# A change to a kernel

A Trainium2 kernel in raw Bass. Each change is traced through the code before it is run; then its result is given, and at the end why.

## The inputs

The reference program's inputs, by name, type and shape:

~~~text
L0_attn_x: float32 [1, 4096, 256]
L0_attn_W_in: float32 [4384, 256]
L0_attn_b_in: float32 [4384]
L0_attn_conv_w: float32 [2304, 4]
L0_attn_dt_bias: float32 [32]
L0_attn_A_log: float32 [32]
L0_attn_D: float32 [32]
L0_attn_norm_w: float32 [2048]
L0_attn_W_out: float32 [256, 2048]
L0_attn_b_out: float32 [256]
L0_ffn_w_gate: float32 [16, 256]
L0_ffn_w1_e: float32 [16, 128, 256]
L0_ffn_w3_e: float32 [16, 128, 256]
L0_ffn_w2_e: float32 [16, 256, 128]
L0_ffn_w1_s: float32 [256, 256]
L0_ffn_w3_s: float32 [256, 256]
L0_ffn_w2_s: float32 [256, 256]
L1_attn_Wq: float32 [256, 256]
L1_attn_gq: float32 [256]
L1_attn_bq: float32 [256]
L1_attn_Wk: float32 [256, 256]
L1_attn_gk: float32 [256]
L1_attn_bk: float32 [256]
L1_attn_Wv: float32 [256, 256]
L1_attn_gv: float32 [256]
L1_attn_bv: float32 [256]
L1_attn_Wp: float32 [256, 256]
L1_attn_bp: float32 [256]
L1_ffn_Wg: float32 [8, 256]
L1_ffn_W1: float32 [8, 512, 256]
L1_ffn_W2: float32 [8, 512, 256]
L1_ffn_W3: float32 [8, 256, 512]
~~~

## The kernel

This version passes the check below. Parts that the changes do not touch are left out, as marked.

~~~python
import numpy as np
import concourse.bass as bass
from concourse import mybir
from contextlib import ExitStack
F32 = mybir.dt.float32
I32 = mybir.dt.int32
ALU = mybir.AluOpType
ACT = mybir.ActivationFunctionType
AX = mybir.AxisListType
ds = bass.ds
P = 128
S, D = 4096, 256
T = S // P
KD = D // P
LN_EPS = 1e-5
BIG = 4
GT = BIG * P
NG = T // BIG
H, HP, N = 32, 64, 128
INTER = H * HP
CH = INTER // P
CC = CH + 2
TAPS = 4
TB = 2
BLK = TB * P
NB = S // BLK
NQ = 4
HQ = H // NQ
CQ = CH // NQ
GW = HQ * HP
STEPS = TB * NQ
VB = 4
VW = P // VB
FAR = -1.0e30
SSD_EPS = 1e-5
# ... lines 36 to 41 stand in the diff
SM0 = E0 + H
N_LOADS = 7
HD = 16
BN_EPS = 1e-5
V_TH, SHARP = 1.0, 4.0
class Step:
# ... lines 48 to 53 left out
    def slot(self, ring):
        return self.n % ring
# ... lines 56 to 60 left out
def reached(eng, sem, step, ring=0, per=1):
# ... lines 62 to 64 left out
def landed(eng, sems, step, ring=0):
    at = step.back(ring)
    if at.n >= 0:
        eng.wait_ge(sems[at.slot(len(sems))], at.rounds(len(sems)) * 16 + 16)
class Chain:
    def __init__(self, eng, sem):
        self.eng, self.sem, self.count = eng, sem, 0
# ... lines 72 to 75 left out
def bcast(ap, n):
    return ap.unsqueeze(2).to_broadcast([ap.shape[0], ap.shape[1], n])
def middle(ap, n):
    return ap.unsqueeze(1).to_broadcast([ap.shape[0], n, ap.shape[1]])
def tokens(dram, t, n=1):
    return dram.rearrange("(t p) d -> p t d", p=P)[:, ds(t, n), :]
class Semaphores:
    def __init__(self, nc, lasting):
        self.nc, self.lasting, self.ctx, self.numbers = nc, lasting, ExitStack(), []
# ... lines 85 to 90 left out
    def __exit__(self, *_):
        with self.nc.Block() as block:
            @block.sync
            def _(sp):
                at = sorted(self.numbers)
                while at:
                    n = 1
                    while n < len(at) and at[n] == at[0] + n:
                        n += 1
                    sp.sem_clear(range(at[0], at[0] + n))
                    at = at[n:]
        self.ctx.close()
def constants(nc, top, sem):
    sb = lambda n, s, d=F32: top.enter_context(nc.sbuf_tensor(n, s, d))
# ... lines 105 to 107 left out
        "before": sb("before", [P, P]),
# ... lines 109 to 111 left out
    with nc.Block() as block:
        @block.gpsimd
        def _(pool):
            nc.gpsimd.memset(k["ident"][:], 0.0).then_inc(zeroed, 1)
            nc.gpsimd.memset(k["upto"][:], 1.0).then_inc(zeroed, 1)
            nc.gpsimd.memset(k["before"][:], 1.0).then_inc(zeroed, 1)
            nc.gpsimd.memset(k["ones"][:], 1.0).then_inc(zeroed, 1)
            pool.wait_ge(zeroed, 4)
            for name, op, fill in (("ident", ALU.not_equal, 1.0), ("upto", ALU.is_ge, 0.0),
                                   ("before", ALU.is_gt, 0.0)):
                nc.gpsimd.affine_select(out=k[name][:], in_=k[name][:], compare_op=op, fill=fill, base=0,
# ... lines 123 to 129 stand in the diff
    with ctx:
        known = stats is not None
        stats = stats if known else sb("stats", [P, T, 6])
# ... lines 133 to 139 left out
        s_xn, s_row = sem(tag + "xn_done"), [sem(f"{tag}rows_stored{n}") for n in range(4)]
        s_t, s_tc, s_p, s_pc, s_q, s_qc = (sem(tag + n) for n in (
            "transposed", "xnT_kept", "projected", "proj_kept", "proj_turned", "small_kept"))
        with nc.Block() as block:
            @block.sync
            def _(sp):
                if x_dram is not None:
                    for n in range(4):
                        sp.dma_start(xs[:, n * 8:n * 8 + 8, :], tokens(x_dram, n * 8, 8)).then_inc(s_x[n], 16)
                for load in loads:
                    load(sp)
                def step(s):
                    g = s.back(1)
                    if g.inside(NG):
                        reached(sp, s_xn, g)
                        sp.dma_start(tokens(rows, g.n * BIG, BIG), xn[:, g.slot(4)]).then_inc(s_row[g.slot(4)], 16)
                pipeline(NG, 1, step)
                for r in range(4):
                    sp.wait_ge(s_row[r], NG // 4 * 16)
            @block.vector
            def _(dve):
                if not known:
                    for n in range(4):
                        dve.wait_ge(s_x[n], 16)
                        for i in range(n * T // 16, (n + 1) * T // 16):
                            for u in range(4):
                                one = lambda a: a[:, ds(i * 4 + u, 1), :].rearrange("p a s -> p (a s)")
                                nc.vector.bn_stats(one(stats), one(xs)).then_inc(s_stats, 1)
# ... lines 168 to 179 left out
                def step(s):
                    if s.inside(NG):
                        reached(dve, s_t, s, 4)
                        landed(dve, s_row, s, 4)
                        for u in range(BIG):
                            t = s.n * BIG + u
                            one = lambda a: a[:, ds(t, 1)]
                            ins = nc.vector.tensor_scalar(xn[:, s.slot(4), u, :],
                                                          xs[:, ds(t, 1), :].rearrange("p a d -> p (a d)"),
# ... lines 189 to 191 left out
                    if q.inside(NG):
                        reached(dve, s_q, q)
                        nc.vector.tensor_copy(small[:, ds(q.n * BIG, BIG), :],
                                              q_ps[:].rearrange("p (t c) -> p t c", t=BIG)[:, :, 0:ns]).then_inc(s_qc, 1)
                pipeline(NG, 3, step)
# ... lines 197 to 202 stand in the diff
                    if g.inside(NG):
                        reached(act, s_t, g)
                        for c in range(KD):
                            ins = nc.scalar.activation(xnT[:, c, ds(g.n * GT, GT)], t_ps[g.slot(2)][c][:], ACT.Copy)
                        ins.then_inc(s_tc, 1)
                    p = s.back(2)
                    if p.inside(NG):
                        reached(act, s_q, p, 2)
                        reached(act, s_p, p)
                        nc.scalar.activation(proj[:, p.slot(2), :], p_ps[:], ACT.Copy).then_inc(s_pc, 1)
                pipeline(NG, 3, step)
            @block.tensor
            def _(pe):
                def step(s):
# ... lines 217 to 225 left out
                    if p.inside(NG):
                        reached(pe, s_pc, p, 1)
                        reached(pe, s_tc, p)
                        for c in range(KD):
                            ins = nc.tensor.matmul(p_ps[:], w_small[:, c, :], xnT[:, c, ds(p.n * GT, GT)],
# ... lines 231 to 233 left out
                    if q.inside(NG):
                        reached(pe, s_qc, q, 1)
                        reached(pe, s_pc, q)
                        for u in range(BIG):
                            ins = nc.tensor.transpose(q_ps[:, u * P:(u + 1) * P],
# ... lines 239 to 245 stand in the diff
    with ctx:
        sc, masked, sel, wgt, rank, pos, tmp = (sb(n, [P, T, e_n]) for n in (
            "sc", "masked", "sel", "wgt", "rank", "pos", "rtmp"))
        cmp = sb("cmp", [P, T, e_n, e_n])
        gs, grank, pair, gcmp = (sb(n, [P, T, GR0]) for n in ("gs", "grank", "pair", "gsel")) if groups else (None,) * 4
        gpc = sb("gcmp", [P, T, GR0, GR0]) if groups else None
        row = sb("row", [P, T])
        onesT = k["ones"][:, 0:T]
        incl = sb("incl", [P, T, e_n])
        cnt, ntf, endt, base = (sb(n, [P, e_n]) for n in ("cnt", "ntf", "endt", "base"))
        nti = sb("nti", [P, e_n], I32)
# ... lines 257 to 267 stand in the diff
        s_cz = sem(tag + "comparisons_zeroed")
        s_iota, s_pad, s_zero, s_zeroed = (sem(tag + n) for n in ("iotas", "pads", "filled", "table_filled"))
        W = T * e_n
        with nc.Block() as block:
            @block.scalar
            def _(act):
                if groups:
                    nc.scalar.activation(sc[:], small[:, :, 0:e_n], ACT.Sigmoid).then_inc(s_sc, 1)
                else:
                    nc.scalar.activation(sc[:], small[:, :, 0:e_n], ACT.Copy).then_inc(s_sc, 1)
                    act.wait_ge(s_e, 1)
                    nc.scalar.activation(wgt[:], tmp[:], ACT.Exp).then_inc(s_ex, 1)
                if extra:
                    extra["scalar"](act)
            @block.tensor
            def _(pe):
                pe.wait_ge(s_sel, 1)
                nc.tensor.matmul(within[:, 0:W], k["before"][:], sel[:].rearrange("p t e -> p (t e)"),
                                 start=True, stop=True)
                nc.tensor.matmul(totals[:, 0:W], k["ones"][:], sel[:].rearrange("p t e -> p (t e)"),
                                 start=True, stop=True).then_inc(s_pre, 1)
                if extra:
                    extra["tensor"](pe)
            @block.gpsimd
            def _(pool):
                for buf in (gpc, cmp) if groups else (cmp,):
                    nc.gpsimd.memset(buf[:], 0.0).then_inc(s_cz, 1)
# ... lines 295 to 311 stand in the diff
            def _(dve):
                link = Chain(dve, s_ch)
                v = nc.vector
                def ranks(dst, src, n, buf):
                    for e in range(n):
                        one = src[:, :, e:e + 1]
                        if e + 1 < n:
                            ins = v.tensor_tensor(buf[:, :, e + 1:, e], one.to_broadcast([P, T, n - 1 - e]), src[:, :, e + 1:], ALU.is_ge)
# ... lines 320 to 367 left out
                link(v.tensor_tensor_scan(endt[:], k["ones"][:, 0:e_n], ntf[:], 0.0, ALU.mult, ALU.add))
                link(v.tensor_tensor(base[:], endt[:], ntf[:], ALU.subtract))
                link(v.tensor_tensor(pos[:], incl[:], tot, ALU.subtract))
                link(v.tensor_tensor(pos[:], pos[:], within[:, 0:W].rearrange("p (t e) -> p t e", e=e_n), ALU.add))
                link(v.scalar_tensor_tensor(pos[:], middle(base[:], T), float(P), pos[:], ALU.mult, ALU.add))
                for q in range(k_n):
                    link(v.scalar_tensor_tensor(tmp[:], rank[:], float(q), pos[:], ALU.is_equal, ALU.mult))
                    link(v.tensor_reduce(posf[:, :, q], tmp[:], AX.X, ALU.add))
                    link(v.scalar_tensor_tensor(tmp[:], rank[:], float(q), wgt[:], ALU.is_equal, ALU.mult))
# ... lines 377 to 385 stand in the diff
                link(v.tensor_scalar(etab[:], ef[:], float(e_n - 1), None, ALU.min))
                if extra:
                    extra["vector"](dve)
def scatter_slots(pool, posi, pay, table, tiles, k_n, s_scat):
    for t in tiles:
        for q in range(k_n):
            pool.indirect_dma_start(table, bass.IndirectOffsetOnAxis(posi[:, t, q:q + 1], 0),
                                    pay[:, t, q, :], None).then_inc(s_scat, 16)
def decay_work(nc, ctx, sem, k, small, bias_dt, a_log, dt, tabs, acum_dram, eacum_dram, w_out, norm_col, s_weights, big):
    sb = lambda n, s, d=F32: ctx.enter_context(nc.sbuf_tensor(n, s, d))
    ps = lambda n: ctx.enter_context(nc.psum_tensor(n, [P, GT], F32))
# ... lines 397 to 411 left out
        link = Chain(pool, s_ch)
# ... lines 413 to 424 left out
        link = Chain(dve, s_rec)
# ... lines 426 to 440 left out
        link = Chain(dve, s_ch2)
# ... lines 442 to 449 left out
    def scalar(act):
# ... lines 451 to 463 left out
        nc.scalar.activation(tabs[:, :, 1:3, :].rearrange("p t a h -> p t (a h)"),
                             tabs[:, :, 1:3, :].rearrange("p t a h -> p t (a h)"), ACT.Exp).then_inc(s_exp, 1)
# ... lines 466 to 477 left out
    def sync(sp):
# ... lines 479 to 481 left out
        for b in range(1, VB):
            sp.dma_start(acum_dram.rearrange("t q b h l -> (t q) b h l")[:, b, :, 0:b * VW],
                         far[:, :, 0:b * VW].to_broadcast([P, HQ, b * VW])).then_inc(s_st, 16)
# ... lines 485 to 495 left out
class Events:
    def __init__(self, sem, per, base=0):
        self.sem, self.per, self.base = sem, per, base
    def wait(self, eng, i, n):
        value = i * self.per + n + self.base
# ... lines 501 to 503 left out
def slots(body):
    for n in range(NB * NQ + DEPTH):
        def at(lag):
            i, q = divmod(n - lag, NQ)
# ... lines 508 to 514 stand in the diff
    PW = BLK + OLD
    with ctx:
        cv = sb("cv", [P, 6, BLK])
# ... lines 518 to 527 left out
        y1 = sb("y1", [P, GW])
        hdd = sb("hdd", [P, 2, GW])
        state = sb("state", [P, INTER])
        sq = sb("sq", [P, 2, CQ, P])
        sqacc = sb("sqacc", [P, TB, CQ, P])
# ... lines 533 to 538 stand in the diff
        ev = lambda name, per, base=0: Events(sem("m_" + name), per, base)
        conv_of = lambda c: c + 2 if c < CH else c - CH
        chunk_of = lambda n: n - 2 if n >= 2 else CH + n
# ... lines 542 to 550 left out
        squared, summed = ev("squared", STEPS), ev("squares_summed", STEPS - TB)
        outd, mok = ev("out_done", STEPS), ev("mo_kept", 1)
        ss_done, ss_kept = ev("ss_done", 1), ev("ss_kept", 1)
# ... lines 554 to 560 stand in the diff
            first = [0, 1] if q == 0 else []
            own = [conv_of(q * CQ + c) for c in range(CQ)]
            soon = first + own[:2]
            return soon + [None] * (4 - len(soon)), own[2:]
# ... lines 565 to 574 stand in the diff
                        src = acum_dram[ds(i * TB + t, 1), q].rearrange("a b h l -> (a b) (h l)")
                        sp.dma_start(ar[:, s % 4].rearrange("p h l -> p (h l)"),
                                     src.unsqueeze(1).to_broadcast([VB, VW, HQ * P])).then_inc(s_ar[s % 4], 16)
# ... lines 578 to 584 left out
                slots(body)
                sp.wait_ge(s_mo, NB * 16 + 16)
# ... lines 587 to 592 stand in the diff
                    s = q * TB + t
                    pool.wait_ge(s_er[t], (i * NQ + q) * 16 + 16)
                    c_copied.wait(pool, i, 1)
                    g.tensor_tensor(er[:, t], er[:, t], middle(cT[:, t * P:(t + 1) * P], HQ), ALU.mult).then_inc(scaled.sem, 1)
                def weigh(i, q, t):
# ... lines 598 to 601 left out
                    g.tensor_tensor(hdd[:, s % 2].rearrange("p (h c) -> p h c", c=HP),
                                    hdt[:, q % 2, t].rearrange("p (h c) -> p h c", c=HP),
                                    bcast(tb[:, t, 0, q * HQ:(q + 1) * HQ], HP), ALU.mult).then_inc(hddd.sem, 1)
                def age(i, q, t):
# ... lines 606 to 609 left out
                    g.tensor_tensor(sv, sv, bcast(tb[:, t, 1, q * HQ:(q + 1) * HQ], HP), ALU.mult).then_inc(aged.sem, 1)
# ... lines 611 to 617 left out
                def body(w, u, v):
                    if w:
# ... lines 620 to 627 stand in the diff
                        scale(i, q, 0)
                        weigh(i, q, 0)
# ... lines 630 to 633 left out
                        add_squares(*v, 1)
                    if u:
# ... lines 636 to 642 stand in the diff
                act.wait_ge(s_bias, 1)
                def first_tap(i, n):
# ... lines 645 to 647 left out
                    a(cv[:, n % 6, :], hp[n % 2][:, OLD:PW], ACT.Identity, bias=bsum[:, c:c + 1],
                      scale=conv[:, c, OLD:TAPS]).then_inc(heva.sem, 1)
# ... lines 650 to 658 left out
                def gate(i, q, c):
# ... lines 660 to 663 left out
                    a(gT[:, q % 2 * CQ + c, :], gp[:, 0:BLK], ACT.Silu, bias=bias[:, cc:cc + 1]).then_inc(gkept.sem, 1)
# ... lines 665 to 674 left out
                def exps(i, q, t):
# ... lines 676 to 678 left out
                    for h in range(HQ):
                        row = ar[:, s % 4, h, :]
                        ins = a(row, row, ACT.Exp, bias=ta[:, t, q * HQ + h:q * HQ + h + 1])
                    ins.then_inc(exped.sem, 1)
                def body(w, u, v):
# ... lines 684 to 701 left out
                    if v and v[1] == NQ - 1:
# ... lines 703 to 705 left out
                        a(mo[:].rearrange("p t d -> p (t d)"), out_ps[:], ACT.Copy).then_inc(mok.sem, 1)
# ... lines 707 to 714 left out
            def _(dve):
# ... lines 716 to 814 left out
            def _(pe):
# ... lines 816 to 830 left out
                def turn(i, n):
                    turn_kept.wait(pe, i, n)
                    silued.wait(pe, i, n // 2 + 1 if n >= 2 else 1)
                    for t in range(TB):
                        rows = slice(t * P, (t + 1) * P)
# ... lines 836 to 919 left out
def expert_loads(wup, up, wdn, down, nu, nd):
    def load(q, e, s):
# ... lines 922 to 942 stand in the diff
        d_ps = [ps("d0"), ps("d1")] if UB == 1 else [ps("d0")] * 2
        RD = 2 if UB == 1 else 1
# ... lines 945 to 957 stand in the diff
                    if n:
                        sp.wait_ge(s_w, 32 * n)
                    load(sp, n, s_w)
                    if n == 0:
                        for t in range(U, nt, U):
                            sp.dma_start(tab[:, t:t + U, :], entries[:, t:t + U, :]).then_inc(s_rest, 16)
                sp.wait_ge(s_w, 32 * e_n)
            @block.gpsimd
            def _(pool):
                def gather(n):
                    if n in (0, U):
                        pool.wait_ge(s_tab if n == 0 else s_rest, 16 if n == 0 else (nt // U - 1) * 16)
                    if n >= XR:
                        pool.wait_ge(s_xt, n - XR + 1)
                        pool.wait_ge(s_xg[n % XR], n // XR * 16)
                    pool.indirect_dma_start(xg[:, n % XR, :], None, rows,
# ... lines 974 to 988 stand in the diff
                    a = s.back(1)
                    if a.inside(nt):
                        reached(act, s_up, a)
                        reached(act, s_hid, a, 2)
                        nc.scalar.activation(sil[:, a.slot(2), :], u_ps[a.slot(2)][0][:, 0:f], ACT.Silu).then_inc(s_sil, 1)
                    b = s.back(2)
                    if b.inside(nt):
                        reached(act, s_ht, b)
                        reached(act, s_dn, b, 2)
                        nc.scalar.activation(hidT[:, b.slot(2), :], h_ps[:, 0:f], ACT.Copy).then_inc(s_hk, 1)
                pipeline(nt, 3, step)
            @block.vector
            def _(dve):
                v = nc.vector
                def step(s):
                    if s.inside(nt):
                        reached(dve, s_xt, s)
                        reached(dve, s_up, s, 2)
                        v.tensor_copy(xgT[:, s.slot(2)].rearrange("p c t -> p (c t)"), x_ps[:, 0:D]).then_inc(s_xk, 1)
                    a = s.back(1)
                    if a.inside(nt):
                        reached(dve, s_sil, a)
# ... lines 1011 to 1023 stand in the diff
                held = {}
                def expert(s):
                    if s.n not in held:
                        held[s.n] = pe.value_load(etab[0:1, ds(s.n, 1)], min_val=0, max_val=e_n - 1)
                    return held[s.n]
                def step(s):
                    if s.inside(nt):
# ... lines 1031 to 1036 left out
                    if a.inside(nt):
                        e = expert(a)
                        pe.wait_ge(s_w, e * 32 + 32)
# ... lines 1040 to 1065 left out
def join_phase(nc, sem, xs, x_dram, mo_dram, ss, b_out, xnT, w13s, w2s, y_dram, stats):
    ctx = ExitStack()
    sb = lambda n, s, d=F32: ctx.enter_context(nc.sbuf_tensor("j_" + n, s, d))
    ps = lambda n: ctx.enter_context(nc.psum_tensor("j_" + n, [P, GT], F32))
    FSC = FS // P
    by_token = y_dram[0:S * K0, :].rearrange("(s k) d -> s (k d)", k=K0)
    with ctx:
# ... lines 1073 to 1077 left out
        d_ps = [ps(f"d{n}") for n in range(BIG)]
# ... lines 1079 to 1083 left out
        with nc.Block() as block:
            @block.sync
            def _(sp):
                def step(s):
                    if s.inside(T):
                        r = s.slot(BIG)
                        sp.wait_ge(s_dk, s.n + 1)
                        sp.dma_start(xr[:, r:r + 1, :], tokens(x_dram, s.n)).then_inc(s_in[r], 16)
                        sp.dma_start(mr[:, r:r + 1, :], tokens(mo_dram, s.n)).then_inc(s_in[r], 16)
                        sp.dma_start(yg[:, r:r + 1].rearrange("p t k d -> p t (k d)"),
                                     tokens(by_token, s.n)).then_inc(s_yg[r], 16)
                pipeline(T, 0, step)
            @block.gpsimd
            def _(pool):
                pool.sem_inc(s_ys, 2)
                for g in range(0, NG):
                    for u in range(BIG):
                        b, t = part[:, u % 2, :], g * BIG + u
                        pool.wait_ge(s_dk, t + BIG - 1)
                        pool.wait_ge(s_yg[u], g * 16 + 16)
                        nc.gpsimd.tensor_tensor(b, yg[:, u, 0, :], yg[:, u, 1, :], ALU.add).then_inc(s_pc, 1)
                        pool.wait_ge(s_pc, t * 2 + 1)
                        nc.gpsimd.tensor_tensor(b, b, yg[:, u, 2, :], ALU.add).then_inc(s_pc, 1)
                        pool.wait_ge(s_pc, t * 2 + 2)
                        nc.gpsimd.tensor_tensor(b, b, yg[:, u, 3, :], ALU.add).then_inc(s_ys, 1)
            @block.scalar
            def _(act):
                act.wait_ge(s_v, 1)
                nc.scalar.activation(rs[:], ss[:], ACT.Sqrt).then_inc(s_std, 1)
                for g in range(0, NG):
                    for c in range(FSC):
                        act.wait_ge(s_up, g * FSC + c + 1)
                        act.wait_ge(s_hs, g * FSC + 1)
                        nc.scalar.activation(sil[:, c, :], h1[c][:], ACT.Silu).then_inc(s_sil, 1)
            @block.vector
            def _(dve):
# ... lines 1120 to 1155 left out
            def _(pe):
# ... lines 1157 to 1181 left out
def attn_phase(nc, sem, k, xs, xnT, w_qkv, w_p, bn_g, bn_b, bp, s_weights, n_weights, posi, pay, table):
    ctx = ExitStack()
    sb = lambda n, s, d=F32: ctx.enter_context(nc.sbuf_tensor("a_" + n, s, d))
    R = 3 * KD
    SCALE = HD ** -0.5
    with ctx:
        raw = sb("raw", [P, R, S])
        stats = sb("stats", [P, R, NG, 6])
# ... lines 1190 to 1194 left out
        s_scat = sem.lasting("a_scattered")
# ... lines 1196 to 1202 left out
        with nc.Block() as block:
            @block.gpsimd
            def _(pool):
                nc.gpsimd.memset(mask[:], 1.0).then_inc(s_m, 1)
                m3 = mask[:].rearrange("p (h d) -> p h d", d=HD)
                for n, (op, base, sign) in enumerate(((ALU.is_ge, 0, 1), (ALU.is_ge, HD - 1, -1))):
                    pool.wait_ge(s_m, n + 1)
                    nc.gpsimd.affine_select(out=m3, in_=m3, compare_op=op, fill=0.0, base=base,
                                            pattern=[[-sign * HD, P // HD], [0, HD]], channel_multiplier=sign).then_inc(s_m, 1)
                pool.wait_ge(s_weights, 16 * n_weights)
                nc.gpsimd.tensor_tensor(xs[:], xs[:], middle(bp[:], T), ALU.add).then_inc(s_bp, 1)
                scatter_slots(pool, posi, pay, table, range(T), K1, s_scat)
                pool.wait_ge(s_scat, T * K1 * 16)
            @block.tensor
            def _(pe):
# ... lines 1218 to 1264 left out
            def _(act):
# ... lines 1266 to 1274 left out
                def v_step(s):
                    if s.inside(NG):
                        reached(act, s_vt, s, 2)
                        for c in range(KD):
                            r = 2 * KD + c
                            ins = nc.scalar.activation(vs[:, s.slot(2), c, :], raw[:, r, ds(s.n * GT, GT)], ACT.Sigmoid,
                                                       bias=a_b[:, r:r + 1], scale=a_s[:, r:r + 1])
# ... lines 1282 to 1285 left out
                def o_step(s):
                    if s.inside(NG):
                        reached(act, s_o, s, 2)
                        reached(act, s_qk, s, 2)
                        for c in range(KD):
                            for dst, r in ((qk, c), (kk, KD + c)):
                                ins = nc.scalar.activation(dst[:, s.slot(2), c, :], raw[:, r, ds(s.n * GT, GT)], ACT.Sigmoid,
                                                           bias=a_b[:, r:r + 1], scale=a_s[:, r:r + 1])
# ... lines 1294 to 1296 left out
            def _(dve):
# ... lines 1298 to 1344 left out
                def o_step(s):
                    if s.inside(NG):
                        reached(dve, s_q, s)
                        v.tensor_tensor(qk[:, s.slot(2)], qk[:, s.slot(2)], kk[:, s.slot(2)], ALU.mult).then_inc(s_qk, 1)
# ... lines 1349 to 1357 left out
def last_phase(nc, sem, xs, y_dram, out):
    ctx = ExitStack()
    sb = lambda n, s, d=F32: ctx.enter_context(nc.sbuf_tensor("l_" + n, s, d))
    by_token = y_dram[0:S * K1, :].rearrange("(s k) d -> s (k d)", k=K1)
    with ctx:
        yg = sb("yg", [P, 4, BIG, K1, D])
        y, o = sb("y", [P, 2, BIG, D]), sb("o", [P, 4, BIG, D])
        s_y, s_o = sem("l_y_summed"), sem("l_summed")
        s_yg = [sem(f"l_loaded{n}") for n in range(4)]
        s_st = sem("l_stored")
        with nc.Block() as block:
            @block.scalar
            def _(act):
                for g in range(NG):
                    if g >= 4:
                        act.wait_ge(s_y, g - 3)
                    act.dma_start(yg[:, g % 4].rearrange("p t k d -> p t (k d)"),
                                  tokens(by_token, g * BIG, BIG)).then_inc(s_yg[g % 4], 16)
            @block.vector
            def _(dve):
                for g in range(NG):
                    dve.wait_ge(s_yg[g % 4], g // 4 * 16 + 16)
                    if g >= 4:
                        dve.wait_ge(s_st, (g - 3) * 16)
                    nc.vector.tensor_tensor(y[:, g % 2], yg[:, g % 4, :, 0, :], yg[:, g % 4, :, 1, :], ALU.add).then_inc(s_y, 1)
                    dve.wait_ge(s_y, g + 1)
                    nc.vector.tensor_tensor(o[:, g % 4], y[:, g % 2], xs[:, g * BIG:(g + 1) * BIG, :], ALU.add).then_inc(s_o, 1)
            @block.sync
            def _(sp):
                for g in range(NG):
                    sp.wait_ge(s_o, g + 1)
                    if g:
                        sp.wait_ge(s_st, g * 16)
                    sp.dma_start(tokens(out, g * BIG, BIG), o[:, g % 4]).then_inc(s_st, 16)
                sp.wait_ge(s_st, NG * 16)
def program(nc, x, w_proj, b_proj, b_dt, conv_w, dt_bias, a_log, d_col, norm_col, w_out, b_out,
            w_small0, w_dt, w13, w2, w13_s, w2_s, w_qkv, w_p, bn_g, bn_b, bp, w_gate1, w12, w3, out):
    dram = lambda n, s, d=F32: nc.dram_tensor(n, s, d, kind="Internal").ap()
# ... lines 1396 to 1402 stand in the diff
        sem = lambda n: top.enter_context(nc.semaphore(n))
        sb0 = lambda ctx: (lambda n, s, d=F32: ctx.enter_context(nc.sbuf_tensor(n, s, d)))
        k = constants(nc, top, sem)
        sb = sb0(top)
# ... lines 1407 to 1419 stand in the diff
            bias, conv, dcol, ncol = sb("bias", [P, CH + CC]), sb("conv", [P, CC, TAPS]), sb("dcol", [P, CH]), sb("ncol", [P, CH])
            with ExitStack() as pre:
                sb = sb0(pre)
                small = sb("small0", [P, T, SM0])
                bias_dt, alog = sb("bias_dt", [P, 2, H]), sb("alog", [P, H])
                with ExitStack() as first:
                    sb = sb0(first)
# ... lines 1427 to 1437 stand in the diff
                            sp.dma_start(wsm[:, :, 0:E0], w_small0).then_inc(s_sm, 16)
                            sp.dma_start(wsm[:, :, E0:SM0], w_dt).then_inc(s_sm, 16)
                            sp.wait_ge(s_sm, 32)
                    pairs = ((bias, b_proj), (conv, conv_w), (dcol, d_col), (ncol, norm_col),
                             (bias_dt[:, 0, :], row(b_dt)), (bias_dt[:, 1, :], row(dt_bias)), (alog, row(a_log)))
# ... lines 1443 to 1460 stand in the diff
        wsm1 = sb0(top)("wsm1", [P, KD, P])
        stats1 = sb0(top)("stats1", [P, T, 6])
        with ExitStack() as e:
# ... lines 1464 to 1466 left out
            with nc.Block() as block:
                @block.vector
                def _(dve):
                    nc.vector.memset(wsm1[:], 0.0).then_inc(s_z1, 1)
                @block.sync
                def _(sp):
                    for d, s in ((w13s, w13_s), (w2s, w2_s), (b_out_sb, row(b_out))):
                        sp.dma_start(d[:], s).then_inc(s_sh, 16)
                    sp.wait_ge(s_z1, 1)
                    for d, s in ((wqkv[:], w_qkv), (wp[:], w_p), (g_sb[:], bn_g), (b_sb[:], bn_b), (bp_sb[:], row(bp)),
                                 (wsm1[:, :, 0:E1], w_gate1)):
                        sp.dma_start(d, s).then_inc(s_w1, 16)
                    sp.wait_ge(s_sh, 48)
                    sp.wait_ge(s_w1, 96)
            with Semaphores(nc, sem) as own:
                join_phase(nc, own, xs, x, mo, ss, b_out_sb, xnT, w13s, w2s, y0, stats1)
        with ExitStack() as e:
            small = sb0(e)("small1", [P, T, E1])
            with Semaphores(nc, sem) as own:
                norm_phase(nc, own, "n1_", k, xs, None, xnT, rows, wsm1, small, E1, [], stats1)
            with Semaphores(nc, sem) as own:
                route_phase(nc, own, "r1_", k, small, E1, K1, NT1, False, posi1, pay1, etab1, table1)
        with Semaphores(nc, sem) as own:
            attn_phase(nc, own, k, xs, xnT, wqkv, wp, g_sb, b_sb, bp_sb, s_w1, 6, posi1, pay1, table1)
        with ExitStack() as e:
            sb = sb0(e)
# ... lines 1493 to 1499 stand in the diff
    a = {n: np.asarray(v) for n, v in i.items()}
    kp = lambda m: np.ascontiguousarray(m.T.reshape(-1, P, m.shape[0]).transpose(1, 0, 2))
# ... lines 1502 to 1535 left out
~~~

## The check

Each version is built for the chip and then run in the instruction-level simulator with its race detector on. The run must end, and the outputs must be finite and agree with the reference within bounds. A version can fail by a data race, a semaphore race, a deadlock, NaN or inf, wrong values, a read of memory that it has not written, or a refusal by the build. The simulator fills memory that was never written with NaN and refuses most reads of bytes that still belong to an earlier tile.

## Change 1, to the kernel above

~~~diff
--- before.py
+++ after.py
@@ -36,6 +36,8 @@
 E0, K0, F0, GR0, TG0 = 16, 4, 128, 4, 2
 E1, K1, F1 = 8, 2, 512
 PAY = 3
+TAG = 2
+RW = D + TAG
 NT0 = S * K0 // P + E0
 NT1 = S * K1 // P + E1
 FS = 256
@@ -123,7 +125,7 @@
                                         pattern=[[1, P]], channel_multiplier=-1).then_inc(built, 1)
             pool.wait_ge(built, 3)
     return k
-def norm_phase(nc, sem, tag, k, xs, x_dram, xnT, rows, w_small, small, ns, loads, stats=None):
+def norm_phase(nc, sem, tag, k, xs, x_dram, xnT, rows, w_small, small, ns, loads, stats=None, blank=None):
     ctx = ExitStack()
     sb = lambda n, s, d=F32: ctx.enter_context(nc.sbuf_tensor(tag + n, s, d))
     ps = lambda n: ctx.enter_context(nc.psum_tensor(tag + n, [P, GT], F32))
@@ -197,6 +199,8 @@
             @block.scalar
             def _(act):
                 act.wait_ge(s_small, 7)
+                if blank:
+                    blank(act)
                 nc.scalar.activation(tmp[:], var[:], ACT.Sqrt).then_inc(s_std, 1)
                 def step(s):
                     g = s.back(1)
@@ -239,7 +243,7 @@
                                                       proj[:, q.slot(2), u * P:(u + 1) * P], k["ident"][:])
                         ins.then_inc(s_q, 1)
                 pipeline(NG, 3, step)
-def route_phase(nc, sem, tag, k, small, e_n, k_n, nt, groups, posi, pay, etab, table, extra=None):
+def route_phase(nc, sem, tag, k, small, e_n, k_n, nt, groups, posi, pay, etab, table=None, extra=None):
     ctx = ExitStack()
     sb = lambda n, s, d=F32: ctx.enter_context(nc.sbuf_tensor(tag + n, s, d))
     ps = lambda n: ctx.enter_context(nc.psum_tensor(tag + n, [P, GT], F32))
@@ -257,11 +261,11 @@
         posf = sb("posf", [P, T, k_n])
         gates = sb("gates", [P, T, k_n])
         tokid, rowid = sb("tokid", [P, T], I32), sb("rowid", [P, T, k_n], I32)
-        padid = sb("padid", [P, nt], I32)
         ji, jf = sb("ji", [1, nt], I32), sb("jf", [1, nt])
         ecmp = sb("ecmp", [1, nt, e_n])
         ef = sb("ef", [1, nt])
-        fill = sb("fill", [P, nt, PAY], I32)
+        if table is not None:
+            padid, fill = sb("padid", [P, nt], I32), sb("fill", [P, nt, PAY], I32)
         within, totals = ps("within"), ps("totals")
         s_sc, s_ch, s_sel, s_pre, s_e, s_ex = (sem(tag + n) for n in (
             "scores", "route_chain", "selected", "counted", "exp_in", "exp_out"))
@@ -295,17 +299,19 @@
                 nc.gpsimd.iota(tokid[:], pattern=[[P, T]], base=0, channel_multiplier=1).then_inc(s_iota, 1)
                 nc.gpsimd.iota(ji[:], pattern=[[1, nt]], base=0, channel_multiplier=0).then_inc(s_iota, 1)
                 nc.gpsimd.iota(rowid[:], pattern=[[P * k_n, T], [1, k_n]], base=0, channel_multiplier=k_n).then_inc(s_iota, 1)
-                nc.gpsimd.iota(padid[:], pattern=[[1, nt]], base=S * k_n, channel_multiplier=nt).then_inc(s_pad, 1)
-                nc.gpsimd.memset(fill[:], 0).then_inc(s_pad, 1)
-                pool.wait_ge(s_pad, 2)
-                nc.gpsimd.tensor_copy(fill[:, :, 2], padid[:]).then_inc(s_zero, 1)
+                if table is not None:
+                    nc.gpsimd.iota(padid[:], pattern=[[1, nt]], base=S * k_n, channel_multiplier=nt).then_inc(s_pad, 1)
+                    nc.gpsimd.memset(fill[:], 0).then_inc(s_pad, 1)
+                    pool.wait_ge(s_pad, 2)
+                    nc.gpsimd.tensor_copy(fill[:, :, 2], padid[:]).then_inc(s_zero, 1)
                 if extra:
                     extra["gpsimd"](pool)
             @block.sync
             def _(sp):
-                sp.wait_ge(s_zero, 1)
-                sp.dma_start(table.rearrange("(p a) b -> p a b", p=P), fill[:]).then_inc(s_zeroed, 16)
-                sp.wait_ge(s_zeroed, 16)
+                if table is not None:
+                    sp.wait_ge(s_zero, 1)
+                    sp.dma_start(table.rearrange("(p a) b -> p a b", p=P), fill[:]).then_inc(s_zeroed, 16)
+                    sp.wait_ge(s_zeroed, 16)
                 if extra:
                     extra["sync"](sp)
             @block.vector
@@ -377,9 +383,11 @@
                     link(v.tensor_reduce(gates[:, :, q], tmp[:], AX.X, ALU.add))
                 link(v.tensor_copy(posi[:], posf[:]))
                 dve.wait_ge(s_iota, 3)
-                link(v.tensor_copy(pay[:, :, :, 0], bcast(tokid[:], k_n)))
-                link(v.tensor_copy(pay[:, :, :, 1].bitcast(F32), gates[:]))
-                link(v.tensor_copy(pay[:, :, :, 2], rowid[:]))
+                if table is not None:
+                    link(v.tensor_copy(pay[:, :, :, 0], bcast(tokid[:], k_n)))
+                last = pay.shape[3] - 1
+                link(v.tensor_copy(pay[:, :, :, last - 1].bitcast(F32), gates[:]))
+                link(v.tensor_copy(pay[:, :, :, last], rowid[:]))
                 link(v.tensor_copy(jf[:], ji[:]))
                 link(v.tensor_tensor(ecmp[:], middle(endt[0:1, :], nt), bcast(jf[:], e_n), ALU.is_le))
                 link(v.tensor_reduce(ef[:], ecmp[:], AX.X, ALU.add))
@@ -508,7 +516,7 @@
             return (i, q) if 0 <= i < NB else None
         body(at(0), at(1), at(2))
 def ssd_phase(nc, sem, k, xpad, w_proj, w_out, bias, conv, d_col, dt, tabs, acum_dram, eacum_dram, ss, mo_dram,
-              posi, pay, table):
+              rows, posi, pay, by_slot, s_blank):
     ctx = ExitStack()
     sb = lambda n, s, d=F32: ctx.enter_context(nc.sbuf_tensor("m_" + n, s, d))
     OLD = TAPS - 1
@@ -533,6 +541,7 @@
         bsum, wsum = sb("bsum", [P, CC]), sb("wsum", [P, OLD, CC])
         early = sb("early", [P, OLD, CC])
         mo = sb("mo", [P, TB, D])
+        xrow = sb("xrow", [P, TB, K0, RW])
         bank = lambda n: ctx.enter_context(nc.psum_tensor("m_" + n, [P, GT], F32))
         hp, gp, up, tr, out_ps = [bank("hp0"), bank("hp1")], bank("gp"), bank("up"), bank("tr"), bank("out")
         yt = [bank("yt0"), bank("yt1")]
@@ -554,7 +563,8 @@
         s_ar = [sem(f"m_rows_loaded{n}") for n in range(4)]
         s_er = [sem(f"m_decay_rows_loaded{n}") for n in range(TB)]
         s_mo = sem("m_mo_stored")
-        s_scat = sem.lasting("m_scattered")
+        s_scat = [sem.lasting(f"m_scattered{n}") for n in range(TB)]
+        s_row = [sem(f"m_token_rows{n}") for n in range(TB)]
         s_bias, s_init, s_dve = (sem("m_" + n) for n in ("tap_bias", "init", "bias_chain"))
         rows_e = eacum_dram.rearrange("t h l -> t (h l)")
         def fresh(q):
@@ -565,10 +575,22 @@
         with nc.Block() as block:
             @block.sync
             def _(sp):
+                def token_rows(i, t):
+                    if i:
+                        sp.wait_ge(s_scat[t], i * (K0 * 16))
+                    row = tokens(rows, i * TB + t)
+                    sp.dma_start(xrow[:, t, :, 0:D], row.to_broadcast([P, K0, D])).then_inc(s_row[t], 16)
+                    sp.dma_start(xrow[:, t, :, D:RW].bitcast(I32), pay[:, i * TB + t]).then_inc(s_row[t], 16)
                 def body(w, u, v):
                     if not w:
                         return
                     i, q = w
+                    if i == 0 and q == 0:
+                        token_rows(0, 0)
+                    if q == 1:
+                        token_rows(i, 1)
+                    if q == NQ - 1 and i + 1 < NB:
+                        token_rows(i + 1, 0)
                     for t in range(TB):
                         s = q * TB + t
                         diag.wait(sp, i, s - 3)
@@ -587,6 +609,7 @@
             @block.gpsimd
             def _(pool):
                 g = nc.gpsimd
+                pool.wait_ge(s_blank, 32)
                 g.memset(state[:], 0.0).then_inc(s_init, 1)
                 pool.wait_ge(s_init, 1)
                 def scale(i, q, t):
@@ -620,8 +643,10 @@
                         i, q = w
                         for n in range(q * TB, q * TB + TB):
                             t, r = divmod(n, K0)
-                            pool.indirect_dma_start(table, bass.IndirectOffsetOnAxis(posi[:, i * TB + t, r:r + 1], 0),
-                                                    pay[:, i * TB + t, r, :], None).then_inc(s_scat, 16)
+                            if r == 0:
+                                pool.wait_ge(s_row[t], i * 32 + 32)
+                            pool.indirect_dma_start(by_slot, bass.IndirectOffsetOnAxis(posi[:, i * TB + t, r:r + 1], 0),
+                                                    xrow[:, t, r, :], None).then_inc(s_scat[t], 16)
                     if u:
                         i, q = u
                         mixed.wait(pool, i, q * TB + TB)
@@ -636,7 +661,8 @@
                         age(i, q, 1)
                         add_squares(i, q, 0)
                 slots(body)
-                pool.wait_ge(s_scat, NB * TB * K0 * 16)
+                for t in range(TB):
+                    pool.wait_ge(s_scat[t], NB * K0 * 16)
             @block.scalar
             def _(act):
                 a = nc.scalar.activation
@@ -922,21 +948,24 @@
         q.dma_start(wup[:, :, e * nu:(e + 1) * nu], up[:, :, e * nu:(e + 1) * nu]).then_inc(s, 16)
         q.dma_start(wdn[:, e * nd:(e + 1) * nd], down[:, e * nd:(e + 1) * nd]).then_inc(s, 16)
     return load
-def expert_phase(nc, sem, tag, k, rows, table, etab, wup, wdown, e_n, f, nt, y_dram, load):
+def expert_phase(nc, sem, tag, k, rows, table, by_slot, etab, wup, wdown, e_n, f, nt, y_dram, load):
     ctx = ExitStack()
     sb = lambda n, s, d=F32: ctx.enter_context(nc.sbuf_tensor(tag + n, s, d))
     ps = lambda n, w=GT: ctx.enter_context(nc.psum_tensor(tag + n, [P, w], F32))
     FC = f // P
     UB = max(1, 2 * f // GT)
     with ctx:
-        U, XR, LAG = 12, 6, 7
-        tab = sb("tab", [P, nt, PAY], I32)
-        xg = sb("xg", [P, XR, D])
+        sorted_rows = by_slot is not None
+        U, XR, LAG, YR = 12, 12 if sorted_rows else 6, 7, 6 if sorted_rows else 4
+        tab = None if sorted_rows else sb("tab", [P, nt, PAY], I32)
+        xg = sb("xg", [P, XR, RW if sorted_rows else D])
         xgT = sb("xgT", [P, 2, KD, P])
         sil = sb("sil", [P, 2, f])
         hid = sb("hid", [P, 2, f])
         hidT = sb("hidT", [P, 2, f])
-        y = sb("y", [P, 4, D])
+        y = sb("y", [P, YR, D])
+        gate_of = lambda n: xg[:, n % XR, D:D + 1] if sorted_rows else tab[:, n, 1:2].bitcast(F32)
+        row_of = lambda n: xg[:, n % XR, D + 1:RW].bitcast(I32) if sorted_rows else tab[:, n, 2:3]
         x_ps = ps("x_ps")
         u_ps = [[ps(f"u{r}{b}") for b in range(UB)] for r in range(2)]
         h_ps = ps("h_ps")
@@ -945,13 +974,27 @@
         s_w = sem(f"{tag}weights")
         s_tab, s_rest = sem(f"{tag}first_entries"), sem(f"{tag}entries")
         s_xg = [sem.lasting(f"{tag}gathered{n}") for n in range(XR)]
-        s_y = [sem.lasting(f"{tag}y_scattered{n}") for n in range(4)]
+        s_y = [sem.lasting(f"{tag}y_scattered{n}") for n in range(YR)]
         s_xt, s_xk, s_up, s_sil, s_hid, s_ht, s_hk, s_dn, s_yk = (sem(tag + n) for n in (
             "x_turned", "x_kept", "up_done", "silu_done", "hidden", "hidden_turned", "hidden_kept",
             "down_done", "y_kept"))
         with nc.Block() as block:
             @block.sync
             def _(sp):
+                def row_tile(n):
+                    if n >= XR:
+                        sp.wait_ge(s_y[(n - XR) % YR], (n - XR) // YR * 16 + 16)
+                    sp.dma_start(xg[:, n % XR, :], by_slot[n * P:(n + 1) * P, :]).then_inc(s_xg[n % XR], 16)
+                if sorted_rows:
+                    row_tile(0)
+                    row_tile(1)
+                    for n in range(e_n):
+                        load(sp, n, s_w)
+                        if 2 + n < XR:
+                            row_tile(2 + n)
+                    for n in range(XR, nt):
+                        row_tile(n)
+                    return
                 entries = table.rearrange("(t p) b -> p t b", p=P)
                 sp.dma_start(tab[:, 0:U, :], entries[:, 0:U, :]).then_inc(s_tab, 16)
                 for n in range(e_n):
@@ -974,15 +1017,15 @@
                                             bass.IndirectOffsetOnAxis(tab[:, n, 0:1], 0)).then_inc(s_xg[n % XR], 16)
                 def scatter(n):
                     pool.wait_ge(s_yk, n + 1)
-                    pool.indirect_dma_start(y_dram, bass.IndirectOffsetOnAxis(tab[:, n, 2:3], 0),
-                                            y[:, n % 4, :], None).then_inc(s_y[n % 4], 16)
+                    pool.indirect_dma_start(y_dram, bass.IndirectOffsetOnAxis(row_of(n), 0),
+                                            y[:, n % YR, :], None).then_inc(s_y[n % YR], 16)
                 for n in range(nt + LAG):
-                    if n < nt:
+                    if n < nt and not sorted_rows:
                         gather(n)
                     if n >= LAG:
                         scatter(n - LAG)
-                for r in range(4):
-                    pool.wait_ge(s_y[r], nt // 4 * 16)
+                for r in range(YR):
+                    pool.wait_ge(s_y[r], nt // YR * 16)
             @block.scalar
             def _(act):
                 def step(s):
@@ -1011,13 +1054,13 @@
                         reached(dve, s_ht, a, 2)
                         second = u_ps[a.slot(2)][UB - 1][:, f * (2 - UB):f * (3 - UB)] if UB == 1 else u_ps[a.slot(2)][1][:, 0:f]
                         v.scalar_tensor_tensor(hid[:, a.slot(2), :], sil[:, a.slot(2), :],
-                                               tab[:, a.n, 1:2].bitcast(F32), second,
+                                               gate_of(a.n), second,
                                                ALU.mult, ALU.mult).then_inc(s_hid, 1)
                     c = s.back(3)
                     if c.inside(nt):
                         reached(dve, s_dn, c)
-                        landed(dve, s_y, c, 4)
-                        v.tensor_copy(y[:, c.slot(4), :], d_ps[c.slot(2)][:, 0:D]).then_inc(s_yk, 1)
+                        landed(dve, s_y, c, YR)
+                        v.tensor_copy(y[:, c.slot(YR), :], d_ps[c.slot(2)][:, 0:D]).then_inc(s_yk, 1)
                 pipeline(nt, 3, step)
             @block.tensor
             def _(pe):
@@ -1396,7 +1439,7 @@
     rows = dram("xn_rows", (S, D))
     acum, eacum = dram("acum_rows_dram", (T, NQ, VB, HQ, P)), dram("eacum_rows_dram", (T, H, P))
     mo = dram("ssd_out", (S, D))
-    table0, table1 = dram("table0", (NT0 * P, PAY), I32), dram("table1", (NT1 * P, PAY), I32)
+    by_slot0, table1 = dram("rows_by_slot0", (NT0 * P, RW)), dram("table1", (NT1 * P, PAY), I32)
     y0, y1 = dram("y_rows0", (S * K0 + NT0 * P, D)), dram("y_rows1", (S * K1 + NT1 * P, D))
     row = lambda ap: ap.partition_broadcast(P)
     with ExitStack() as top:
@@ -1407,13 +1450,14 @@
         xpad = sb("xnT", [P, KD, TAPS - 1 + S])
         xnT = xpad[:, :, TAPS - 1:]
         posi0, posi1 = sb("posi0", [P, T, K0], I32), sb("posi1", [P, T, K1], I32)
-        pay0, pay1 = sb("pay0", [P, T, K0, PAY], I32), sb("pay1", [P, T, K1, PAY], I32)
+        pay0, pay1 = sb("pay0", [P, T, K0, TAG], I32), sb("pay1", [P, T, K1, PAY], I32)
         etab0, etab1 = sb("etab0", [1, NT0], I32), sb("etab1", [1, NT1], I32)
         b_out_sb = sb("b_out_sb", [P, D])
         ss = sb("ss", [P, T])
-        s_w0, s_w1 = sem("layer0_weights"), sem("layer1_weights")
+        s_w0, s_w1, s_blank = sem("layer0_weights"), sem("layer1_weights"), sem("slots_blanked")
         with ExitStack() as ssd:
             sb = sb0(ssd)
+            blank_row, blank_tag = sb("blank_row", [P, 1, D]), sb("blank_tag", [P, NT0, TAG], I32)
             dt = sb("dt", [P, T, H])
             tabs = sb("tabs", [P, T, 3, H])
             wpj, wo = sb("wpj", [P, KD, (CH + CC) * P]), sb("wo", [P, CH, D])
@@ -1427,11 +1471,23 @@
                     xs = sb("xs0", [P, T, D])
                     wsm = sb("wsm0", [P, KD, P])
                     s_sm, s_z = sem("small0_weights"), sem("small0_zeroed")
+                    s_bs = sem("blank_set")
+                    def blank(q):
+                        slots_of = by_slot0.rearrange("(p a) w -> p a w", p=P)
+                        q.wait_ge(s_bs, 3)
+                        q.dma_start(slots_of[:, :, 0:D], blank_row[:].to_broadcast([P, NT0, D])).then_inc(s_blank, 16)
+                        q.dma_start(slots_of[:, :, D:RW].bitcast(I32), blank_tag[:]).then_inc(s_blank, 16)
                     with nc.Block() as block:
                         @block.vector
                         def _(dve):
                             nc.vector.memset(wsm[:], 0.0).then_inc(s_z, 1)
                             nc.vector.memset(xpad[:, :, 0:TAPS - 1], 0.0)
+                        @block.gpsimd
+                        def _(pool):
+                            nc.gpsimd.memset(blank_row[:], 0.0).then_inc(s_bs, 1)
+                            nc.gpsimd.memset(blank_tag[:, :, 0:1], 0).then_inc(s_bs, 1)
+                            nc.gpsimd.iota(blank_tag[:, :, 1:2], pattern=[[1, NT0], [0, 1]], base=S * K0,
+                                           channel_multiplier=NT0).then_inc(s_bs, 1)
                         @block.sync
                         def _(sp):
                             sp.wait_ge(s_z, 1)
@@ -1443,18 +1499,18 @@
                     loads = [lambda sp, d=d, s=s: sp.dma_start(d if isinstance(d, bass.AP) else d[:], s).then_inc(s_w0, 16)
                              for d, s in pairs]
                     with Semaphores(nc, sem) as own:
-                        norm_phase(nc, own, "n0_", k, xs, x, xnT, rows, wsm, small, SM0, loads)
+                        norm_phase(nc, own, "n0_", k, xs, x, xnT, rows, wsm, small, SM0, loads, blank=blank)
                 with ExitStack() as e, Semaphores(nc, sem) as own:
-                    route_phase(nc, own, "r0_", k, small, E0, K0, NT0, True, posi0, pay0, etab0, table0,
+                    route_phase(nc, own, "r0_", k, small, E0, K0, NT0, True, posi0, pay0, etab0, None,
                                 decay_work(nc, e, own, k, small, bias_dt, alog, dt, tabs, acum, eacum, wo, ncol, s_w0, ((wo, w_out), (wpj, w_proj))))
             with Semaphores(nc, sem) as own:
-                ssd_phase(nc, own, k, xpad, wpj, wo, bias, conv, dcol, dt, tabs, acum, eacum, ss, mo, posi0, pay0, table0)
+                ssd_phase(nc, own, k, xpad, wpj, wo, bias, conv, dcol, dt, tabs, acum, eacum, ss, mo, rows, posi0, pay0, by_slot0, s_blank)
         with ExitStack() as e:
             sb = sb0(e)
             wup, wdn = sb("wup0", [P, KD, E0 * 2 * F0]), sb("wdn0", [P, E0 * D])
             load = expert_loads(wup, w13, wdn, w2, 2 * F0, F0 // P * D)
             with Semaphores(nc, sem) as own:
-                expert_phase(nc, own, "e0_", k, rows, table0, etab0, wup, wdn, E0, F0, NT0, y0, load)
+                expert_phase(nc, own, "e0_", k, None, None, by_slot0, etab0, wup, wdn, E0, F0, NT0, y0, load)
         xs = sb0(top)("xs", [P, T, D])
         wqkv, wp = sb0(top)("wqkv", [P, KD, 3 * D]), sb0(top)("wp", [P, KD, D])
         g_sb, b_sb, bp_sb = sb0(top)("g_sb", [P, 3 * KD]), sb0(top)("b_sb", [P, 3 * KD]), sb0(top)("bp_sb", [P, D])
@@ -1493,7 +1549,7 @@
             wup, wdn = sb("wup1", [P, KD, E1 * 2 * F1]), sb("wdn1", [P, E1 * (F1 // P) * D])
             load = expert_loads(wup, w12, wdn, w3, 2 * F1, F1 // P * D)
             with Semaphores(nc, sem) as own:
-                expert_phase(nc, own, "e1_", k, rows, table1, etab1, wup, wdn, E1, F1, NT1, y1, load)
+                expert_phase(nc, own, "e1_", k, rows, table1, None, etab1, wup, wdn, E1, F1, NT1, y1, load)
         with Semaphores(nc, sem) as own:
             last_phase(nc, own, xs, y1, out)
 def layout(i):
~~~

### Trace

1. Hunks in the diff's order.
 - Constants: `TAG = 2`, `RW = D + TAG` = 258.
 - `norm_phase`: gains `blank`, called by ScalarE after `act.wait_ge(s_small, 7)`.
 - `route_phase`: `table` becomes optional; `padid`, `fill`, their fill and the store are conditional; `pay` columns are counted from the end.
 - `ssd_phase`: new `xrow`, `s_row[2]`, `s_scat[2]`; SP builds 258-wide rows; Pool scatters them into `by_slot`, after `pool.wait_ge(s_blank, 32)`.
 - `expert_phase`: `by_slot` mode with XR=12, YR=6, no `tab`; SP loads `xg` rows directly; the weight loop is rewritten and ends in `return`.
 - `program`: `by_slot0` replaces `table0`; `pay0` narrows to 2; `blank_row`, `blank_tag`, `s_blank`, `s_bs` appear.

2. Who fills the blank sources? Pool does a memset of `blank_row`, a memset of tag column 0 and an iota of column 1, each +1 on `s_bs`. `q.wait_ge(s_bs, 3)` is the full total. NT0 = 4096*4/128+16 = 144. The iota gives 16384 + a + 144p, last 16384 + 143 + 18288 = 34815, and `y0` has 16384 + 18432 = 34816 rows. In bounds. The columns are disjoint, so no Pool instruction overwrites another's output.

3. Does the blank cover `by_slot0`? The view `"(p a) w -> p a w"` takes 128*144 = 18432 rows; columns 0:256 come from the broadcast row, 256:258 from the tag. Every byte is written. The broadcast is on the source, which the Trainium skill's DMA page allows. Each engine gets about 8*144 = 1152 short runs, far below 65,535. `blank_row` and `blank_tag` live in the `ssd` stack, past `pool.wait_ge(s_blank, 32)`; two DMAs of 16 make exactly 32. The later scatters are issued after that wait, so write after write is ordered.

4. Do the pay columns agree? For layer 0 `last` = 1: gate in column 0, row id in column 1. `xrow[:, t, :, D:RW]` has shape [128,4,2], and `pay[:, i * TB + t]` the same. `gate_of` reads column D, `row_of` column D+1, and the blank has 0 and the pad row there. For layer 1 `last` = 2: token, gate, row as before. `s_iota` still gets three increments. The removed `s_zero` and `s_zeroed` waits go with the removed producers.

5. `xrow` reuse. Pool at (i,0) and (i,1) scatters t=0, at (i,2) and (i,3) t=1. SP calls `token_rows(i,1)` at q=1, after `s_scat[1] >= 64*i`, and `token_rows(i+1,0)` at q=3, after `s_scat[0] >= 64*(i+1)`. For i=0: `s_row[0]` reaches 32, four scatters give `s_scat[0]`=64, SP then refills. For i=7: the `s_scat[1]` wait is 448. The last call is `token_rows(7,1)`, and `token_rows(8,0)` is barred by `i + 1 < NB`, NB=16: so correction, blocks run to i=15, the last call is `token_rows(15,1)` with a wait of 960, and `token_rows(16,0)` is barred. Final waits are 16*64 = 1024 per t. No later scatter of a slot can precede the refill, so every wait is a full total.

6. Can those waits lock SP and Pool? SP at (i,3) needs Pool's w part of (i,1), which follows Pool's u and v parts of slot (i,0), about (i-1,3) and (i-1,2). SP has by then issued its slots up to (i,2). SP at (i,1) needs Pool's (i-1,3) w part, likewise two slots back. Pool at (i,2) needs rows issued by SP at (i,1). No cycle is visible in the printed lines; parts of the SP and Pool bodies are left out.

7. `xg` ring in layer 0. Tiles 0..11 load without a wait, tile 12 waits `s_y[0] >= 16`, tile 13 `s_y[1] >= 16`, tile 18 `s_y[0] >= 32`, tile 143 (n-XR = 131) `s_y[5] >= 352`. The scatter of tile n-12 follows `s_yk`, hence the down matmul, the gate read by VectorE and the turn by TensorE. Its completion frees the slot, `row_of` included. Scatter n+6 needs `landed(dve, s_y, c, YR)` for n, so each `s_y` has one DMA in flight. The closing total 144//6*16 = 384 is right. For layer 1, 72//4*16 = 288 with XR=6, YR=4, as before.

8. The readers of tag columns: TensorE's wait on `s_xg` is in left-out lines 1031 to 1036. If it holds as for the gathered rows, VectorE's gate read is ordered through `s_sil`, and Pool's through `s_yk`. `gate_of` is a [128,1] fp32 SBUF operand, legal for VectorE.

9. The weight loop. Old lines: `if n: sp.wait_ge(s_w, 32 * n)` before `load(sp, n, s_w)`, and at the end `sp.wait_ge(s_w, 32 * e_n)`. New sorted branch: `for n in range(e_n): load(sp, n, s_w)` followed by `row_tile(2 + n)` while 2+n < 12, then `return`. Both waits are gone from this branch. Does something else hold load n+1 back? `row_tile(n)` waits only for n >= 12, which comes after the whole loop. So SP issues 16 loads, each two DMAs of +16 on the one `s_w`: up to 32 DMAs in flight.

10. Who waits on intermediate values? TensorE: `e = expert(a)` then `pe.wait_ge(s_w, e * 32 + 32)`. For e=0 the value is 32. It is meant for `wup` and `wdn` of expert 0, but the pair for expert 1, or `wup` of 0 with `wup` of 1, also adds up to 32. For e=7, 256 can come from any sixteen DMAs of the thirty-two. Only e=15, value 512, is a full total.

11. Does queue order close it? All loads go through SP. The DMA page of the Trainium skill says completion is not FIFO per issuing engine and that two DMAs in flight on one semaphore can let a wait pass before the earlier has landed. Nothing printed orders load n+1 after load n's completion. So the wait at 32 can be met by different increments, and the matmul's read of expert 0's weights is then unordered against their DMA write too.

12. The missing final wait. TensorE's last wait reaches 512 only if expert 15 owns some tile; `etab` is capped to 15, and trailing pad tiles take that value, so the clear of `s_w` after the block is usually covered. This adds little beside step 9.

13. Space. `xrow` adds 2*4*258*4 = 8256 bytes, the blanks 1024 + 1152, while `pay0` gives back 512. In the expert phase `xg` grows 6240 and `y` 2048 bytes, `tab` returns 1728. The full SSD total cannot be formed from the printed lines. Semaphores grow by little more than a dozen.

14. Weighing. The blanking, the tags, the `xrow` ring and the `xg` ring close. The one fault that stands is in `expert_phase` for layer 0: thirty-two DMAs on `s_w` with intermediate waits and no `sp.wait_ge(s_w, 32 * n)`. It is a matter of structure, present on every schedule, and the wait itself is met before the racing weight read. A semaphore race is forecast, with a data race on `wup`/`wdn` as its consequence and next candidate.

Verdict before the run: it fails with a semaphore race (chance of passing: 13 in 100).

### Result

The version failed with a semaphore race.

~~~text
SemaphoreRace: PE (I-22175) waits for semaphore $197 e0_weights >= 32, which can be met by SP (I-19112) (incremented it to 16), SP (I-19113) (incremented it to 32) and also by SP (I-19118) (incremented it to 80), SP (I-19119) (incremented it to 96): on hardware the wait may pass after either.
~~~

## Trying a fix

Steps 9 to 11 found it: PE's wait for `e0_weights` >= 32 is met by SP I-19112 and I-19113, or by I-19118 and I-19119. The sorted branch has to regain the wait before each load; its closing wait returns too, for the clear.

~~~diff
--- before.py
+++ after.py
@@ -990,4 +990,6 @@
                     row_tile(1)
                     for n in range(e_n):
+                        if n:
+                            sp.wait_ge(s_w, 32 * n)
                         load(sp, n, s_w)
                         if 2 + n < XR:
@@ -995,4 +997,5 @@
                     for n in range(XR, nt):
                         row_tile(n)
+                    sp.wait_ge(s_w, 32 * e_n)
                     return
                 entries = table.rearrange("(t p) b -> p t b", p=P)
~~~

Load n is issued only after 32*n, the full total of all earlier loads, so TensorE's wait at `e * 32 + 32` has one possible set of increments. The closing 512 is the sum of thirty-two DMAs. No deadlock: the loads wait only for earlier loads, and tiles 2 to 11 follow in the same loop. No space or semaphore is added. The remaining risk is a second fault hidden by the first, perhaps in left-out lines. Chance of passing: 85 in 100.

The patched version passed the check.

The pass bears out the cause in the simulator; the patched version was not run on a chip. The wait before each load cures the fault and gives up the overlap of one expert's load with the next. Row tiles from 3 on now also queue behind those waits. The try's "has to" is too strong: a semaphore of its own for each expert's pair of DMAs, not tried here, would also leave no increment that a wait does not count. Trailing tile 143, capped to expert 15, likely makes TensorE wait for 512 even without the closing wait.

## Why change 1 failed

Where DMAs count on one semaphore, an increment that a wait did not count is safe only when it is ordered after the wait or after the increments that the wait counted; here it was neither. The passing kernel held this with `sp.wait_ge(s_w, 32 * n)`, which the `table` branch keeps. A chip could read stale weights: the DMA page of the Trainium skill reports stale data where two in-flight DMAs share a semaphore.

The trace in hindsight. The forecast was right. Steps 9 to 11 decided it.

Step 12 is false in "only if expert 15 owns some tile", and its "usually covered" is too weak. The 16 tile counts round up 16384 entries and sum to at most 143, so with NT0 = 144 tile 143 is a pad that `etab` caps to 15, and TensorE waits for 512 in every run. That count rests on `ntf` lines left out.

Step 5's "The last call is `token_rows(7,1)`" is false, and the step itself corrects it to `token_rows(15,1)`.

Steps 6 and 8 rested partly on left-out lines. The patched version's pass settles the open doubts on slot order and the gate read in the simulator only. The data race on `wup`/`wdn` named in step 14 was not reported by any run.

To carry over. When a load loop is copied into a new branch, check that the wait between loads comes along if several DMAs count on one semaphore and a consumer waits for an intermediate value: every increment that the consumer's wait does not count must be ordered after that wait or after the increments that it counts.
